# Three-direction selective-scan layer, cosine-feature attention block and mixture-of-experts layer

A Trainium2 kernel in Tile, and a series of changes to it. Each change is traced through the code, then its result is given.

The kernel runs a selective scan over each image in three token orders, then attention whose queries and keys are the same cosine features, then a routed expert layer. Generators wrapped in `Pace` are stepped between attention rounds, so scan, opening and closing work is traced among the attention matmuls. In `loop`, `scores` multiplies 32-partition row groups of a key chunk and a query block into "s" PSUM tiles, ScalarE writes their exponentials into "e" tiles, and `values` accumulates them into one "acc" bank per turn. With `mirror`, the diagonal chunk is computed only as "top", "odd" and "even" rounds, and `turned` transposes the blocks above the diagonal to supply those below it. Slots of each tag are reused in order of first write, and the framework orders every reuse and every cross-engine dependency.

## The inputs

The reference program's inputs, by name, type and shape:

~~~text
x: float32 [4, 64, 64, 128]
L0_conv_in_proj_w: float32 [512, 128]
L0_conv_conv_w: float32 [256, 4]
L0_conv_conv_b: float32 [256]
L0_conv_x_proj_w: float32 [40, 256]
L0_conv_dt_proj_w: float32 [256, 8]
L0_conv_dt_proj_b: float32 [256]
L0_conv_A_log: float32 [256, 16]
L0_conv_D: float32 [256]
L0_conv_conv_w_b: float32 [256, 4]
L0_conv_conv_b_b: float32 [256]
L0_conv_x_proj_w_b: float32 [40, 256]
L0_conv_dt_proj_w_b: float32 [256, 8]
L0_conv_dt_proj_b_b: float32 [256]
L0_conv_A_log_b: float32 [256, 16]
L0_conv_D_b: float32 [256]
L0_conv_conv_w_s: float32 [256, 4]
L0_conv_conv_b_s: float32 [256]
L0_conv_x_proj_w_s: float32 [40, 256]
L0_conv_dt_proj_w_s: float32 [256, 8]
L0_conv_dt_proj_b_s: float32 [256]
L0_conv_A_log_s: float32 [256, 16]
L0_conv_D_s: float32 [256]
L0_conv_out_proj_w: float32 [128, 256]
L1_attn_rx_theta: float32 [8]
L1_attn_ry_theta: float32 [8]
L1_attn_w_comb: float32 [128, 128]
L1_attn_b_comb: float32 [128]
L1_attn_w1: float32 [512, 8]
L1_attn_b1: float32 [512]
L1_attn_w2: float32 [128, 512]
L1_attn_b2: float32 [128]
L1_attn_g1: float32 [128]
L1_attn_beta1: float32 [128]
L1_attn_g2: float32 [128]
L1_attn_beta2: float32 [128]
L1_ffn_gate_w: float32 [64, 128]
L1_ffn_gate_b: float32 [64]
L1_ffn_weight1: float32 [64, 129, 512]
L1_ffn_weight2: float32 [64, 513, 128]
~~~

## The kernel

This version passes the check below. Parts that the changes do not touch are left out, as marked.

~~~python
from contextlib import ExitStack
from itertools import chain
import math
import numpy as np
import concourse.bacc as bacc
import concourse.bass as bass
import concourse.tile as tile
from concourse import bass_utils, mybir
from concourse.masks import make_identity
F32 = mybir.dt.float32
AF = mybir.ActivationFunctionType
ALU = mybir.AluOpType
PSUM = bass.MemoryType.PSUM
P = 128
C = 128
L = 4096
NT = L // P
DI = 256
NS = 16
R = 8
SLICES = 16
BANKS = 5
ORDERS = {0: (0, 1, 2), 1: (1, 2, 0)}
T = 1024
NC = L // T
NS2 = NS // 2
NB = DI // 8
B_ROW, C_ROW, X_ROWS = 8, 40, 104
H, D, FFN = 16, 8, 512
VW = 9
VJ = 60
QB = 512
F32R = mybir.dt.float32r
HIGH = 0xFFFFF000
TWO_PI_HI = 6.28125
TWO_PI_LO = 2.0 * math.pi - TWO_PI_HI
ROUND = 1.5 * 2.0**23
E = 64
TOP = 8
GE = 4
def rstd_of(nc, out, var, eps_col, exponent_col):
    nc.gpsimd.tensor_tensor(out, var, eps_col.to_broadcast(list(var.shape)), ALU.add)
    nc.gpsimd.tensor_tensor(out, out, exponent_col.to_broadcast(list(var.shape)), ALU.pow)
def column(nc, pool, value, tag):
    t = pool.tile([P, 1], F32, tag=tag, name=tag)
    nc.vector.memset(t, value)
    return t
def cosine(nc, out, a, turns, half_pi):
    nc.vector.tensor_scalar(turns, a, 1.0 / (2.0 * math.pi), ROUND, ALU.mult, ALU.add)
    nc.vector.tensor_scalar_sub(turns, turns, ROUND)
    nc.vector.scalar_tensor_tensor(a, turns, -TWO_PI_HI, a, ALU.mult, ALU.add)
    nc.vector.scalar_tensor_tensor(a, turns, -TWO_PI_LO, a, ALU.mult, ALU.add)
    nc.scalar.activation(a, a, AF.Abs)
    nc.scalar.activation(out, a, AF.Sin, bias=half_pi[: a.shape[0]], scale=-1.0)
def norm_tokens(nc, pool, out, src, eps, mhalf, tag):
    n = src.shape[1]
    stats = pool.tile([P, n, 6], F32, tag="ln_stats", name=f"st_{tag}")
    mv = pool.tile([P, n, 2], F32, tag="ln_mv", name=f"mv_{tag}")
    rstd = pool.tile([P, n], F32, tag="ln_rstd", name=f"rs_{tag}")
# ... lines 60 to 67 left out
PE = "pe"
WAIT = "wait"
def flow(pieces, width, apart):
    pieces, active = iter(pieces), []
    more = True
    while more or active:
# ... lines 74 to 79 left out
        for a in list(active):
# ... lines 81 to 84 left out
            a[1] += a[2] is not WAIT
def turned(nc, a, turns, bias=None):
    if bias:
        nc.scalar.activation(turns, a, AF.Identity, scale=1.0 / (2.0 * math.pi), bias=bias[0])
        nc.scalar.activation(turns, turns, AF.Identity, bias=bias[1])
    else:
        nc.vector.tensor_scalar(turns, a, 1.0 / (2.0 * math.pi), ROUND, ALU.mult, ALU.add)
        nc.vector.tensor_scalar_sub(turns, turns, ROUND)
    nc.vector.scalar_tensor_tensor(a, turns, -TWO_PI_HI, a, ALU.mult, ALU.add)
    nc.vector.scalar_tensor_tensor(a, turns, -TWO_PI_LO, a, ALU.mult, ALU.add)
    if bias:
        nc.scalar.activation(a, a, AF.Abs)
    else:
        nc.vector.scalar_tensor_tensor(a, a, -1.0, a, ALU.mult, ALU.max)
class Bank:
    def __init__(self, pool, n):
        self.pool, self.free = pool, n
    def grab(self, name):
        assert self.free
        self.free -= 1
        return self.pool.tile([P, 512], F32, tag="bank", name=name)
    def take(self, name):
        yield PE
        while not self.free:
            yield PE
        return self.grab(name)
    def leave(self):
        self.free += 1
def scan_weights(nc, const, load, load_ps, ident, in_proj_w, out_proj_w, dirs):
    w_z = const["fill"].tile([P, DI], F32, name="w_z")
    w_out = const["all"].tile([P, 2, C], F32, name="w_out")
    w_in = load.tile([P, 4, C], F32, tag="w_in", name="raw_in")
    nc.sync.dma_start(out=w_in, in_=in_proj_w.rearrange("(k p) c -> p k c", p=P))
    ps = load_ps.tile([P, 512], F32, tag="ps", name="ps_in")
# ... lines 119 to 121 left out
    raw = load.tile([P, DI], F32, tag="raw", name="raw_out")
    nc.sync.dma_start(out=raw, in_=out_proj_w)
    ps = load_ps.tile([P, 512], F32, tag="ps", name="ps_out")
# ... lines 125 to 128 left out
    for i, d in enumerate(dirs):
        w = {}
        raw = load.tile([R + 2 * NS, DI], F32, tag="raw", name=f"raw_x{i}")
        nc.sync.dma_start(out=raw, in_=d["x_proj_w"])
        w["x"] = const["fill"].tile([P, 2, X_ROWS], F32, name=f"w_x{i}")
        nc.gpsimd.memset(w["x"], 0.0)
        for m in range(2):
            ps = load_ps.tile([P, 512], F32, tag="ps", name=f"ps_x{i}_{m}")
# ... lines 137 to 140 left out
        raw = load.tile([P, 2, X_ROWS], F32, tag="raw_dt", name=f"raw_dt{i}")
# ... lines 142 to 145 left out
        w["dt"] = const["fill"].tile([X_ROWS, 2, P], F32, name=f"w_dt{i}")
        ps = load_ps.tile([P, 512], F32, tag="ps", name=f"ps_dt{i}")
# ... lines 148 to 150 left out
        for name in ("conv_b", "dt_proj_b"):
            w[name] = const["fill"].tile([P, 2], F32, name=f"{name}{i}")
            nc.scalar.dma_start(out=w[name], in_=d[name].rearrange("(m p) -> p m", p=P))
        w["D"] = const["all"].tile([P, DI // 32], F32, name=f"D{i}")
        for g in range(4):
            nc.scalar.dma_start(out=w["D"][32 * g : 32 * g + 32], in_=d["D"].rearrange("(k p) -> p k", p=32))
        taps = load.tile([P, 2, 4], F32, tag="taps", name=f"taps{i}")
        nc.scalar.dma_start(out=taps, in_=d["conv_w"].rearrange("(m p) k -> p m k", p=P))
        w["conv"] = const["fill"].tile([P, 4, DI], F32, name=f"conv{i}")
        for k in range(4):
            ps = load_ps.tile([P, 512], F32, tag="ps", name=f"ps_cv{i}_{k}")
            for m in range(2):
                cut = load.tile([P, C], F32, tag="cut", name=f"cut{i}_{k}_{m}")
# ... lines 164 to 167 left out
    for i, w in enumerate(ws):
        w["A"] = const["all"].tile([P, 2, NB // 2], F32, name=f"A{i}")
    return w_z, w_out, ws
def orders(b):
    return ORDERS[min(b, 1)]
def early(b, order, c):
    return b == 0 or (b == 1 and order == orders(b)[0] and c < 2)
def decays(nc, dirs, ws, inputs):
    while 0 not in inputs.normed:
        yield WAIT
    for d, w in zip(dirs, ws):
        a_log = d["A_log"].rearrange("(k d) (q n) -> d q n k", d=16, n=NS2)
        for c in range(16):
            for q in range(2):
                nc.sync.dma_start(out=w["A"][c * NS2 : (c + 1) * NS2, q, :], in_=a_log[c, q])
    yield
class Inputs:
    def __init__(self, tc, ctx, x, w_z, ws, cols, dram, ident):
        nc = self.nc = tc.nc
        self.x, self.w_z, self.ws, self.cols, self.dram, self.ident = x, w_z, ws, cols, dram, ident
        const = ctx.enter_context(tc.tile_pool(name="i_const", bufs=1))
        self.big = ctx.enter_context(tc.tile_pool(name="i_big", bufs=1))
        self.piece = ctx.enter_context(tc.tile_pool(name="i_piece", bufs=1))
        self.small = ctx.enter_context(tc.tile_pool(name="i_small", bufs=2))
        self.ps = ctx.enter_context(tc.tile_pool(name="i_ps", bufs=BANKS, space=PSUM))
        group = const.tile([P, 32, 4], F32, name="group")
# ... lines 194 to 205 left out
    def banks(self, n, name):
        while self.held + n > BANKS:
            yield WAIT
        self.held += n
        return [self.ps.tile([P, 512], F32, tag="a", name=f"{name}_{i}") for i in range(n)]
    def bank(self, name):
        return (yield from self.banks(1, name))[0]
    def leave(self):
        self.held -= 1
    def pieces(self, images):
        for b in images:
            self.sz[b] = self.dram.tile([DI, L], F32, name=f"d_sz_{b}")
# ... lines 218 to 226 left out
    def norm(self, b):
# ... lines 228 to 232 left out
        xn = self.big.tile([P, L + 6], F32, tag="xn", name=f"xn_{b}")
        nc.gpsimd.memset(xn[:, 0:3], 0.0)
        nc.gpsimd.memset(xn[:, L + 3 :], 0.0)
        stats = self.small.tile([P, L // 512, 6], F32, tag="stats", name=f"stats_{b}")
        def bring(g):
            x_g = self.piece.tile([P, 8, C], F32, tag="x_g", bufs=2, name=f"x_{b}_{g}")
            nc.sync.dma_start(out=x_g, in_=xin[:, g * 8 : g * 8 + 8, :])
            return x_g
# ... lines 241 to 262 left out
        mv = self.small.tile([P, 2], F32, tag="mv", name=f"mv_{b}")
        nc.vector.bn_aggr(mv, stats.rearrange("p g s -> p (g s)"))
        gm = self.small.tile([P, 4], F32, tag="gm", name=f"gms_{b}")
# ... lines 266 to 284 left out
    def slices(self, b):
        nc, xn = self.nc, self.normed[b]
        xs = self.big.tile([P, L + 3], F32, tag="xs", name=f"xs_{b}")
# ... lines 288 to 295 left out
    def gate(self, b, g):
        nc, xn = self.nc, self.normed[b]
        s_g = self.piece.tile([P, 2, T], F32, tag="u", bufs=2, name=f"z_{b}_{g}")
# ... lines 299 to 315 left out
    def of_chunk(self, b, order, c):
# ... lines 317 to 320 left out
        made = {
            "delta": self.dram.tile([DI, T], F32, name=f"d_delta_{key}"),
            "du": self.dram.tile([DI, T], F32, name=f"d_du_{key}"),
            "u": self.dram.tile([DI, T], F32, name=f"d_u_{key}"),
            "bc": self.dram.tile([2, NS, T], F32, name=f"d_bc_{key}"),
        }
        def keep(name, t):
            nc.sync.dma_start(out=made[name].rearrange("(m p) t -> p m t", p=P), in_=t)
        def reads(k, g):
            at = c * T + g * 512
            if order == 1:
                end = L + 6 - at - k
                return src[:, end - 512 : end][:, ::-1]
            return src[:, at + k : at + k + 512]
        halves = [slice(g * 512, (g + 1) * 512) for g in range(T // 512)]
        u = self.piece.tile([P, 2, T], F32, tag="u", bufs=2, name=f"u_{key}")
# ... lines 337 to 350 left out
        xd = self.piece.tile([X_ROWS, T], F32, tag="xd", name=f"xds_{key}")
# ... lines 352 to 360 left out
        r = self.piece.tile([P, 2, T], F32, tag="r", name=f"r_{key}")
# ... lines 362 to 390 left out
class Scans:
    AHEAD = 2
    def __init__(self, tc, ctx, ws, ident, bank, dram):
        nc = self.nc = tc.nc
        self.ws, self.bank, self.dram = ws, bank, dram
        const = ctx.enter_context(tc.tile_pool(name="s_const", side="right", bufs=1))
        self.rows = ctx.enter_context(tc.tile_pool(name="s_rows", side="right", bufs=2))
        self.deep = ctx.enter_context(tc.tile_pool(name="s_deep", side="right", bufs=3))
        self.small = ctx.enter_context(tc.tile_pool(name="s_small", side="right", bufs=2))
        self.sel = const.tile([P, 2, 32], F32, name="sel")
# ... lines 401 to 408 left out
    def of_image(self, b, made, alone=False):
        nc = self.nc
        self.steps[b] = self.stored[b] = 0
        for order in range(1, 3):
            self.sums[b, order] = self.dram.tile([DI, L], F32, name=f"d_y_{b}_{order}")
        for c in range(NC):
            self.sums[b, 0, c] = self.dram.tile([DI, T], F32, name=f"d_y_{b}_0_{c}")
# ... lines 416 to 418 left out
        def rows_of(order, c, q):
            for i, name in enumerate(("B", "C")):
                if alone and 2 * (c % 2) + q == 3:
                    t = self.lone.tile([P, T], F32, tag=name, name=f"{name}{q}_{b}_{order}_{c}")
                else:
                    t = self.rows.tile([P, T], F32, tag=name, bufs=3, name=f"{name}{q}_{b}_{order}_{c}")
# ... lines 425 to 429 left out
            if c < NC - 1:
                ends[order, c] = self.small.tile([P, NB], F32, tag="ends", name=f"ends_{b}_{order}_{c}")
        def load(s):
# ... lines 433 to 438 left out
            for name, bufs in (("delta", 3), ("du", 4)):
                t = self.deep.tile([P, T], F32, tag=name, bufs=bufs, name=f"{name}_{b}_{s}")
# ... lines 441 to 444 left out
            if j == 0:
                u = self.rows.tile([P, T // 4], F32, tag="u", bufs=3, name=f"us_{b}_{s}")
# ... lines 447 to 449 left out
        def exp(s):
            order, c, k, j = steps[s]
            t = tiles["delta", s]
            if j % 2 == 0:
                tag, bufs = ("dB", 3) if alone else ("dA", 2)
                tiles["delta", s] = self.deep.tile([P, T], F32, tag=tag, bufs=bufs, name=f"dA_{b}_{s}")
            A = self.ws[order]["A"][:, j % 2, 2 * k + j // 2].unsqueeze(1)
            nc.scalar.activation(tiles["delta", s], t, AF.Exp, scale=A)
        def inputs(s):
            order, c, k, j = steps[s]
            du = tiles["du", s]
            if alone:
                tiles["du", s] = self.ps.tile([P, T], F32, tag="dB", name=f"dB_{b}_{s}")
            elif j % 2 == 0:
                tiles["du", s] = self.deep.tile([P, T], F32, tag="dB", bufs=3, name=f"dB_{b}_{s}")
            nc.vector.tensor_mul(tiles["du", s], du, spread[order, c, "B", j % 2])
        def step(s):
# ... lines 467 to 470 left out
            h = self.deep.tile([P, T], F32, tag=tag, bufs=2, name=f"h_{b}_{s}")
# ... lines 472 to 475 left out
            if alone:
                if s + 1 < n:
                    inputs(s + 1)
                tiles["du", s] = self.lone.tile([P, T], F32, tag="hC", bufs=6, name=f"hC_{b}_{s}")
# ... lines 480 to 485 left out
        def product(s):
            order, c, k, j = steps[s]
            part, turn = divmod(4 * k + j - 8, 3)
            later = orders(b)[orders(b).index(order) + 1 :]
            chunk = (b, order, c + 1) if c + 1 < NC else (b, later[0], 0) if later else (b + 1, orders(b + 1)[0], 0)
            if part < 0 or turn == 1 or chunk not in made or early(*chunk):
                return
            of, m, at = made[chunk], part // 4, part % 4 * (T // 4)
            cut = slice(m * P, (m + 1) * P), slice(at, at + T // 4)
            if turn == 0:
                for name in ("delta", "u"):
                    t = self.extra.tile([P, T // 4], F32, tag=f"x_{name}", name=f"x_{name}_{b}_{s}")
                    nc.sync.dma_start(out=t, in_=of[name][cut])
                    tiles["x", name] = t
            else:
                t, u = tiles.pop(("x", "delta")), tiles.pop(("x", "u"))
                nc.vector.tensor_mul(t, t, u)
                nc.gpsimd.dma_start(out=of["du"][cut], in_=t)
        def total(s, y):
            order, c, k, j = steps[s]
            hC = tiles.pop(("du", s))
            for g in range(4):
                nc.tensor.matmul(
                    y[32 * g : 32 * g + 32, : T // 4], self.sel[:, j // 2, :], hC[:, 256 * g : 256 * g + 256],
                    start=(j == 0), stop=(j == 3),
                )
        def out(s, y):
            order, c, k, j = steps[s]
            u = tiles.pop(("u", s - 3))
            o = self.rows.tile([P, T // 4], F32, tag="o", name=f"o_{b}_{s}")
# ... lines 516 to 545 left out
        def have(s):
            while (b,) + steps[s][:2] not in made:
                yield
# ... lines 549 to 560 left out
        def sums(s):
            if s % 4 in (1, 2):
                first = s // 4 * 4 - 4 + (0 if s % 4 == 1 else 2)
                total(first, y)
                total(first + 1, y)
        def finish(s, y):
            out(s, y)
            self.bank.leave()
        for s in range(n):
# ... lines 570 to 572 left out
            if turn == 1:
                while not self.bank.free:
                    self.did.add("wait")
                    yield
                y = self.bank.grab(f"y_{b}_{s}")
# ... lines 578 to 597 left out
        while not self.bank.free:
            self.did.add("wait")
            yield
        y = self.bank.grab(f"y_{b}_{n}")
# ... lines 602 to 608 left out
class Attention:
    def __init__(self, tc, ctx, w, gate, cols, ident, bank, dram, t1, w_out, scans, sz, x):
# ... lines 611 to 614 left out
        const = ctx.enter_context(tc.tile_pool(name="a_const", bufs=1))
        self.half_pi = column(nc, const, math.pi / 2.0, "a_half_pi")
        def rows(name, n):
            t = const.tile([P, n], F32, name=f"bc_{name}")
            nc.scalar.dma_start(out=t, in_=w[name].partition_broadcast(P))
            return t
        self.theta = rows("rx_theta", D)
        self.bc = {k: rows(k, C) for k in ("b_comb", "b2", "g1", "beta1", "g2", "beta2")}
        self.b1 = const.tile([P, 4], F32, name="b1")
        nc.scalar.dma_start(out=self.b1, in_=w["b1"].rearrange("(f p) -> p f", p=P))
        self.cos_ry = const.tile([D, 3], F32, name="cos_ry")
        nc.scalar.dma_start(out=self.cos_ry[:, 0:1], in_=w["ry_theta"].unsqueeze(1))
        cosine(nc, self.cos_ry[:, 2:3], self.cos_ry[:, 0:1], self.cos_ry[:, 1:2], self.half_pi)
        self.w_comb = const.tile([P, C], F32, name="w_comb")
        self.w1 = const.tile([D, FFN], F32, name="w1")
        self.w2 = const.tile([P, 4, C], F32, name="w2")
        self.gate = const.tile([P, E], F32, name="gate")
        self.gate_b = const.tile([2 * E, 1], F32, name="gate_b")
        for k in range(2):
            nc.scalar.dma_start(out=self.gate_b[k * E : (k + 1) * E], in_=gate_b.unsqueeze(1))
        with tc.tile_pool(name="a_load", bufs=1) as load, tc.tile_pool(
            name="a_load_ps", bufs=2, space=PSUM
        ) as load_ps:
            raw = load.tile([P, C], F32, name="raw_comb")
            nc.sync.dma_start(out=raw, in_=w["w_comb"])
            ps = load_ps.tile([P, 512], F32, tag="ps", name="ps_comb")
            nc.tensor.transpose(ps[:, :C], raw, ident)
            nc.vector.tensor_copy(self.w_comb, ps[:, :C])
            raw = load.tile([P, 4, D], F32, name="raw_w1")
            nc.sync.dma_start(out=raw, in_=w["w1"].rearrange("(f p) d -> p f d", p=P))
            ps = load_ps.tile([P, 512], F32, tag="ps", name="ps_w1")
# ... lines 646 to 648 left out
            raw = load.tile([P, FFN], F32, name="raw_w2")
            nc.sync.dma_start(out=raw, in_=w["w2"])
            ps = load_ps.tile([P, 512], F32, tag="ps", name="ps_w2")
# ... lines 652 to 654 left out
            raw = load.tile([E, C], F32, name="raw_gate")
            nc.scalar.dma_start(out=raw, in_=gate_w)
            ps = load_ps.tile([P, 512], F32, tag="ps", name="ps_gate")
            nc.tensor.transpose(ps[:, :E], raw, ident[:E, :E])
            nc.vector.tensor_copy(self.gate, ps[:, :E])
        self.small = ctx.enter_context(tc.tile_pool(name="a_small", bufs=2))
# ... lines 661 to 664 left out
    def begin(self, loop):
        tc = self.tc
        self.pieces_of(loop, 2)
        self.big = loop.enter_context(tc.tile_pool(name="a_big", bufs=1))
        self.mid = loop.enter_context(tc.tile_pool(name="a_mid", bufs=2))
        self.exps = loop.enter_context(tc.tile_pool(name="a_exps", bufs=5))
        self.ps_s = loop.enter_context(tc.tile_pool(name="a_ps_s", bufs=3, space=PSUM))
        self.ps_o = loop.enter_context(tc.tile_pool(name="a_ps_o", bufs=1, space=PSUM))
    def pieces_of(self, ctx, n, ahead=2, opening=True):
        nc, self.ahead = self.nc, ahead
        self.one = ctx.enter_context(self.tc.tile_pool(name=f"a_one{n}", bufs=1))
        self.n, self.hidden = n, 0
        self.values = []
        for i in range(2 if opening else 0):
            v_g = self.one.tile([P, 4, 4, VJ], F32, tag=f"v_g{i}", name=f"v_g{n}_{i}")
            nc.gpsimd.memset(v_g, 0.0)
            heads = v_g[:, :, :, : 4 * VW].rearrange("p j t (k e) -> p j t k e", e=VW)
            for j in range(4):
                nc.gpsimd.memset(heads[:, j, :, :, D], 1.0)
            self.values.append((v_g, [heads[:, j, :, :, :D] for j in range(4)]))
    def piece(self, shape, tag, name):
        return self.one.tile(shape, F32, tag=tag, bufs=self.n, name=name)
    def tokens(self, b, g, angles):
# ... lines 688 to 691 left out
        c, part = divmod(g, T // 512)
        while self.scans.stored[b] < min(8 * (2 * NC + c + 1) + 2, 8 * 3 * NC):
            yield WAIT
        srcs = [(self.sums[b, 1], cut), (self.sums[b, 2], cut), (self.sums[b, 0, c], slice(part * 512, part * 512 + 512))]
# ... lines 696 to 698 left out
        for m in range(2):
            rows = slice(m * P, (m + 1) * P)
            parts = []
            for i, (src, cols) in enumerate(srcs + [(self.sz[b], cut)]):
                tag, bufs = ("y0", 2 * self.n) if i == 0 else (f"p{i - 1}", self.ahead)
                t = self.one.tile([P, 512], F32, tag=tag, bufs=bufs, name=f"y{i}_{b}_{g}_{m}")
# ... lines 705 to 708 left out
            y = parts[0]
            for t, op in zip(parts[1:], (ALU.add, ALU.add, ALU.mult)):
                nc.vector.tensor_tensor(y, y, t, op)
            ys.append(y)
# ... lines 713 to 739 left out
    def pause(self):
        if self.cut:
            yield PE
    def settle(self, n=1):
        for _ in range(n * self.lag):
            yield
    def norm(self, out, src, name):
        nc = self.nc
        stats = self.small.tile([P, 4, 6], F32, tag="ln_stats", name=f"st_{name}")
        mv = self.small.tile([P, 4, 2], F32, tag="ln_mv", name=f"mv_{name}")
        rstd = self.small.tile([P, 4], F32, tag="ln_rstd", name=f"rs_{name}")
# ... lines 751 to 760 left out
    def opening(self, b):
        self.u[b] = self.dram.tile([P, NT, C], F32, name=f"d_un_{b}")
        self.v[b] = self.dram.tile([P, 4, NT, VJ], F32, name=f"d_v_{b}")
        self.q[b] = self.dram.tile([H, 6, D, L], F32, name=f"d_q_{b}")
        self.angled[b] = 0
        angles, parts = [], []
        for half in range(2):
            angles.append(self.one.tile([P, 4, 512], F32, tag="h", bufs=self.n - 1, name=f"ang_{b}_{half}"))
# ... lines 769 to 772 left out
    def heads(self, b, half, angles):
        while self.angled[b] < 4 * half + 4:
            yield WAIT
        for _ in range(4 if self.n == 2 else 1):
            yield
        self.nc.scalar.activation(angles, angles, AF.Sin, bias=self.half_pi, scale=-1.0)
        yield
        yield
        yield from flow((self.rings(b, g, angles[:, g % 4, :]) for g in range(4 * half, 4 * half + 4)), 2, 2)
# ... lines 782 to 813 left out
    def loop(self, b, beside, by_block=False, mirror=False):
        nc = self.nc
        self.cut = by_block
        self.context[b] = self.dram.tile([P, L], F32, name=f"d_ctx_{b}")
        self.total[b] = self.dram.tile([L // QB, H, QB], F32, name=f"d_sum_{b}")
        self.whole[b] = 0
        turns = [(j, qb) for j in range(4) for qb in range(L // QB)]
        if by_block:
            turns.sort(key=lambda turn: turn[1])
        queries, keys, weights, es, accs, later = {}, {}, {}, {}, {}, {}
        rounds, chunks, held, mirrors = [], [], {}, []
        for j, qb in turns:
            order = [qb] + [g for g in range(NT // 4) if g != qb] if mirror else range(NT // 4)
            base = len(chunks)
            chunks += [(j, g) for g in order]
            turn = [(j, qb, base + x // 4, x % 4) for x in range(NT)]
            if mirror:
                own, turn = [(j, qb, base, kind) for kind in ("top", "odd", "even")], turn[4:]
                turn = own[:1] + turn[:9] + own[1:2] + turn[9:18] + own[2:] + turn[18:]
            rounds += turn
        per = len(rounds) // len(turns)
        def halves(to, j, cut, first):
            src = self.q[b].rearrange("(k j) x d t -> j k (x d) t", j=4)[j]
            nc.sync.dma_start(out=to, in_=src[:, first * D : (first + 4) * D, cut])
        def fetch(at):
            if at >= len(chunks):
                return
            j, g = chunks[at]
            if held.get(g) != j:
                held[g] = j
                keys[g] = self.big.tile([P, QB], F32, tag="keys", bufs=10, name=f"key_{b}_{at}")
                halves(keys[g], j, slice(g * QB, (g + 1) * QB), 0)
                weights[g] = self.big.tile([P, 4, VJ], F32, tag="values", bufs=10, name=f"val_{b}_{at}")
                nc.sync.dma_start(out=weights[g], in_=self.v[b][:, j, g * 4 : g * 4 + 4, :])
            keys[f"{at}"], weights[f"{at}"] = keys[g], weights[g]
        def masked(j, qb):
            t = self.mid.tile([P, QB], F32, tag="qm", name=f"qm_{b}_{j}_{qb}")
            halves(t, j, slice(qb * QB, (qb + 1) * QB), 2)
            queries[j, qb] = t
        def product(to, at, kind, k, cut):
            rows = slice(32 * k, 32 * k + 32)
            key = keys[f"{at}"][rows, kind * P : kind * P + P]
            nc.tensor.matmul(
                to, key.bitcast(F32R), queries[rounds[self.at][:2]][rows, cut].bitcast(F32R), start=True, stop=True,
            )
        def scores(i):
            j, qb, at, kind = rounds[i]
            self.at, es[i] = i, []
            for pair in range(2):
                s_ps = self.ps_s.tile([P, 2, QB], F32, tag="s", name=f"s_{b}_{i}_{pair}")
                for k in range(2):
                    if kind == "odd":
                        product(s_ps[:, k, :384], at, 1, 2 * pair + k, slice(128, 512))
                        product(s_ps[:, k, 384:], at, 3, 2 * pair + k, slice(384, 512))
                    elif kind == "even":
                        product(s_ps[:, k, :256], at, 2, 2 * pair + k, slice(256, 512))
                    else:
                        product(s_ps[:, k, :], at, 0 if kind == "top" else kind, 2 * pair + k, slice(0, 512))
                e = self.exps.tile([P, 2, QB], F32, tag="e", name=f"e_{b}_{i}_{pair}")
                wide = slice(0, 256 if kind == "even" else 512)
                nc.scalar.activation(e[:, :, wide], s_ps[:, :, wide], AF.Exp, scale=1.0 / math.sqrt(D))
                es[i].append(e)
        def add(j, qb, at, kc, k, cut, e, start=False, stop=False):
            v = weights[f"{at}"][:, kc, :]
            nc.tensor.matmul(
                accs[j, qb][32 * k : 32 * k + 32, cut], v[:, k * VW : k * VW + 32], e, start=start, stop=stop,
            )
        def values(i):
            j, qb, at, kind = rounds[i]
            if i % per == 0:
                accs[j, qb] = self.ps_o.tile([P, QB], F32, tag="acc", name=f"acc_{b}_{j}_{qb}")
            for k in range(4):
                if kind == "even":
                    add(j, qb, at, 2, k, slice(256, 512), es[i][k // 2][:, k % 2, :256])
                elif kind == "odd":
                    add(j, qb, at, 1, k, slice(128, 512), es[i][k // 2][:, k % 2, :384])
                else:
                    kc = 0 if kind == "top" else kind
                    add(j, qb, at, kc, k, slice(0, 512), es[i][k // 2][:, k % 2, :], i % per == 0, i % per == per - 1)
            if kind == "odd":
                for k in range(4):
                    add(j, qb, at, 3, k, slice(384, 512), es[i][k // 2][:, k % 2, 384:])
            if kind == "top":
                turned(i, [(0, 1), (0, 2)])
                mirrors.append((i, [(0, 3)]))
            elif kind == "odd":
                turned(i, [(1, 2), (1, 3)])
            elif kind == "even":
                turned(i, [(2, 3)])
            if i not in (m[0] for m in mirrors):
                del es[i]
        def block_of(i, r, c, k):
            return es[i][k // 2][:, k % 2, (c - r) * P : (c - r) * P + P]
        def turned(i, blocks):
            j, qb, at, _ = rounds[i]
            n = len(blocks)
            ps = self.ps_s.tile([P, 2, QB], F32, tag="s", name=f"t_{b}_{i}_{blocks[0][1]}")
            for x, (r, c) in enumerate(blocks):
                for k in range(4):
                    nc.tensor.transpose(ps[:, x, k * P : k * P + P], block_of(i, r, c, k), self.ident)
            m = self.mid.tile([P, 2, 4, P], F32, tag="mirror", bufs=1, name=f"m_{b}_{i}_{blocks[0][1]}")
            nc.vector.tensor_copy(m[:, :n].rearrange("p x k t -> p x (k t)"), ps[:, :n])
            def added():
                for x, (r, c) in enumerate(blocks):
                    for k in range(4):
                        add(j, qb, at, c, k, slice(r * P, r * P + P), m[:, x, k, :])
            waiting.append(added)
        waiting = []
        def sums(j, qb, i):
            av = self.mid.tile([P, QB], F32, tag="av", bufs=1, name=f"av_{b}_{j}_{qb}")
            (nc.vector.tensor_copy if by_block else nc.scalar.copy)(av, accs.pop((j, qb)))
            cut = slice(qb * QB, (qb + 1) * QB)
            def store():
                for k in range(4):
                    h = 4 * k + j
                    nc.gpsimd.dma_start(
                        out=self.context[b][h * D : h * D + D, cut], in_=av[32 * k : 32 * k + D, :]
                    )
                nc.gpsimd.dma_start(
                    out=self.total[b][qb].rearrange("(k j) t -> j k t", j=4)[j], in_=av[D::32, :]
                )
                if by_block and j == 3:
                    self.whole[b] = qb + 1
            later[i + 3] = store
        masked(*turns[0])
# ... lines 939 to 941 left out
        seen = -1
        for i, (j, qb, at, kind) in enumerate(rounds):
            if at > seen:
                seen = at
# ... lines 946 to 948 left out
            if i % per == per - 12 and i + 12 < len(rounds):
                masked(*rounds[i + 12][:2])
            if i in later:
                later.pop(i)()
            while waiting:
                waiting.pop()()
            for of, blocks in mirrors:
                turned(of, blocks)
                del es[of]
            mirrors.clear()
            beside(i)
            values(i)
            if i % per == per - 1:
                sums(j, qb, i)
        for i in sorted(later):
            later[i]()
        self.whole[b] = L // QB
    def after(self, b, gs=range(L // QB), to=None):
        nc, blocks = self.nc, slice(gs[0], gs[-1] + 1)
        tiles = self.t1[b].rearrange("(t p) c -> p t c", p=P)
        mid = self.dram.tile([P, NT, C], F32, name=f"d_x1_{b}_{gs[0]}")
        share = self.dram.tile([len(gs), H, QB], F32, name=f"d_share_{b}_{gs[0]}")
        if b not in self.t2:
            self.t2[b] = self.dram.tile([P, NT, C], F32, name=f"d_t2_{b}")
            self.xn[b] = self.dram.tile([P, NT, C], F32, name=f"d_xn_{b}")
            self.logits[b] = self.dram.tile([E, L], F32, name=f"d_lg_{b}")
# ... lines 975 to 977 left out
        z = self.small.tile([P, NT, D], F32, tag="z", bufs=1, name=f"z_{b}_{gs[0]}")
        def spread(name):
            return self.bc[name].unsqueeze(1).to_broadcast([P, 4, C])
        def flat(t):
            return t.rearrange("p t c -> p (t c)")
        def shares():
            def rows(t):
                return t.rearrange("q h t -> (q h t)").rearrange("(p t) -> p t", p=P)
# ... lines 986 to 1026 left out
        def second(g):
# ... lines 1028 to 1047 left out
            h = self.one.tile([P, 4, 512], F32, tag="h", bufs=max(1, self.n - 1), name=f"h_{b}_{g}")
# ... lines 1049 to 1116 left out
        def cosines():
            turns = self.small.tile([P, NT, D], F32, tag="zturns", bufs=1, name=f"zturn_{b}_{gs[0]}")
            zs, turns = (t[:, 4 * gs[0] : 4 * blocks.stop, :] for t in (z, turns))
            turned(nc, zs, turns)
            for _ in range(4 if self.n == 2 else 0):
                yield
            nc.scalar.activation(zs, zs, AF.Sin, bias=self.half_pi, scale=-1.0)
            yield
            yield
# ... lines 1126 to 1129 left out
DEEP = 12
class Experts:
    def __init__(self, tc, ctx, ident, weight1, weight2, block, nb):
        nc = self.nc = tc.nc
        self.tc, self.ident, self.weight1, self.weight2, self.block, self.nb = tc, ident, weight1, weight2, block, nb
        self.const = const = ctx.enter_context(tc.tile_pool(name="e_const", bufs=1, side="right"))
        self.some = ctx.enter_context(tc.tile_pool(name="e_some", bufs=2, side="right"))
        self.bias_2 = const.tile([P, C], F32, name="bias_2")
        for k in range(2):
            nc.scalar.dma_start(out=self.bias_2[k * E : (k + 1) * E], in_=weight2[:, FFN, :])
        self.bias_1 = const.tile([P, 4, E], F32, name="bias_1")
        self.chosen = [const.tile([P, L], F32, name=f"chosen_{j}") for j in range(nb // 2)]
        self.pooled = const.tile([P, E, 32], F32, name="pooled")
        nc.gpsimd.memset(self.pooled, 0.0)
        self.share = const.tile([P, nb // 2], F32, name="share")
        self.diagonal = const.tile([P, nb // 2, E], F32, name="diagonal")
        self.found, self.ahead, self.rooms = {}, [], 0
    def biases(self):
        nc, bank = self.nc, self.block.bank
        raw = self.some.tile([E, FFN], F32, tag="x", bufs=4, name="raw_bias")
        nc.sync.dma_start(out=raw, in_=self.weight1[:, C, :])
        yield
        cut = self.some.tile([E, 4, P], F32, tag="x", bufs=4, name="bias_cut")
# ... lines 1153 to 1161 left out
    def search(self, images, blocks):
        nc = self.nc
        rows = slice(images[0] % 2 * E, images[-1] % 2 * E + E)
        prob = self.const.tile([P, L], F32, tag="prob", name=f"prob_{images[0]}")
        best = self.some.tile([P, TOP + QB], F32, tag="best", bufs=1, name=f"best_{images[0]}")
        self.found[images] = rows, prob, best
        while self.block.closed[images[-1]] < blocks:
            yield WAIT
        for b in images:
            own = slice(b % 2 * E, b % 2 * E + E)
            nc.sync.dma_start(out=prob[own, : blocks * QB], in_=self.block.logits[b][:, : blocks * QB])
        yield
        nc.vector.max(out=best[rows, :TOP], in_=prob[rows, : blocks * QB])
        yield
    def rest(self, images, blocks):
        rows, prob, best = self.found[images]
        return prob[rows, blocks * QB :], best[rows, TOP : TOP + L - blocks * QB]
    def choice(self, images, blocks):
        nc, some, key = self.nc, self.some, images[0]
        rows, prob, best = self.found[images]
        top = some.tile([P, TOP], F32, tag="top", name=f"top_{key}")[rows]
# ... lines 1183 to 1186 left out
        low = some.tile([P, 1], F32, tag="low", name=f"low_{key}")[rows]
# ... lines 1188 to 1190 left out
        total = some.tile([P, NC], F32, tag="total", name=f"total_{key}")[rows]
# ... lines 1192 to 1208 left out
    def pool(self, b, g):
        nc, bank, rows = self.nc, self.block.bank, slice(b % 2 * E, b % 2 * E + E)
        x = self.some.tile([P, 4, C], F32, tag="x", bufs=4, name=f"x_{b}_{g}")
# ... lines 1212 to 1221 left out
        wT = self.some.tile([P, 4, E], F32, tag="wT", name=f"wT_{b}_{g}")
# ... lines 1223 to 1236 left out
    def gather(self, images):
        yield from flow((self.pool(b, g) for b in images for g in range(NT // 4)), 2, 3)
    def weights(self, stream, g, by):
        nc, es = self.nc, slice(g * GE, (g + 1) * GE)
        w1 = stream.tile([P, GE, FFN], F32, tag="w1", name=f"w1_{g}")
        by.dma_start(out=w1, in_=self.weight1[es, :C, :].rearrange("e d h -> d e h"))
        w2 = stream.tile([P, GE, 4, C], F32, tag="w2", name=f"w2_{g}")
# ... lines 1244 to 1248 left out
    def answer(self, g, w, o_all, pool):
# ... lines 1250 to 1257 left out
        raw = pool.tile([P, 4, P], F32, tag="raw", name=f"hr_{g}")
# ... lines 1259 to 1265 left out
        h = pool.tile([P, 4, GE, 32], F32, tag="h", name=f"hs_{g}")
# ... lines 1267 to 1283 left out
    def room(self, ctx, n, side="left"):
        self.rooms += 1
        return ctx.enter_context(self.tc.tile_pool(name=f"e_stream{self.rooms}", bufs=n, side=side)), n
    def prefetch(self, room, by):
        pool, n = room
        for _ in range(n):
            self.ahead.append((self.weights(pool, len(self.ahead), by), pool))
    def answers(self, ctx, out):
        nc, tc, bank, nb = self.nc, self.tc, self.block.bank, self.nb
        once = ctx.enter_context(tc.tile_pool(name="e_once", bufs=1))
        pool = ctx.enter_context(tc.tile_pool(name="e_pool", bufs=2))
        deep = ctx.enter_context(tc.tile_pool(name="e_deep", bufs=DEEP))
# ... lines 1296 to 1300 left out
        def bring(i):
            b, g = tokens[i]
            t = deep.tile([P, 4, C], F32, tag="t", name=f"t_{b}_{g}")
            nc.gpsimd.dma_start(out=t, in_=self.block.t2[b][:, g * 4 : g * 4 + 4, :])
            ts[b, g] = t
        o_all = once.tile([P, ng, C], F32, name="o_all")
        def group(g):
            yield from self.answer(g, loaded.pop(g), o_all, pool)
            if g + n < ng:
                loaded[g + n] = self.weights(self.ahead[g % n][1], g + n, nc.sync)
            elif len(ts) < DEEP:
                bring(len(ts))
# ... lines 1313 to 1315 left out
        answers = [once.tile([P, C], F32, name=f"answer_{j}") for j in range(nb // 2)]
        by_image = self.block.dram.tile([nb, E, C], F32, name="d_answers")
# ... lines 1318 to 1350 left out
class Pace:
    def __init__(self, *parts):
        self.parts, self.credit, self.done, self.then = chain(*parts), 0.0, False, None
    def step(self):
        self.credit -= 1
        self.then = next(self.parts, self)
        self.done = self.then is self
    def run(self, share):
        self.credit += share
        while self.credit >= 1 and not self.done:
            self.step()
    def turn(self, share, free):
        self.credit = min(self.credit + share, 3.0)
        while self.credit >= 1 and not self.done and (free or self.then is not PE):
            free = free and self.then is not PE
            self.step()
    def rest(self):
        while not self.done:
            self.run(1.0)
def tile_kernel(tc, ctx, x, in_proj_w, dirs, out_proj_w, attn, gate, weight1, weight2, out):
# ... lines 1371 to 1373 left out
    dram = ctx.enter_context(tc.tile_pool(name="dram", bufs=1, space=bass.MemoryType.DRAM))
    t1 = [dram.tile([L, C], F32, name=f"t1_{b}") for b in range(nb)]
    const = ctx.enter_context(tc.tile_pool(name="const", bufs=1))
    ident = const.tile([P, P], F32, name="ident")
    make_identity(nc, ident)
    cols = column(nc, const, 1e-5, "eps"), column(nc, const, -0.5, "mhalf")
    all_const = ctx.enter_context(tc.tile_pool(name="w_all", bufs=1))
# ... lines 1381 to 1383 left out
    with ExitStack() as fill:
        consts = {"all": all_const, "fill": fill.enter_context(tc.tile_pool(name="w_fill", bufs=1))}
        with tc.tile_pool(name="w_load", bufs=2) as load, tc.tile_pool(
# ... lines 1387 to 1391 left out
        scans.bank = Bank(fill.enter_context(tc.tile_pool(name="s_bank", bufs=1, space=PSUM)), 1)
        scans.lone = fill.enter_context(tc.tile_pool(name="s_lone", bufs=1))
        scans.ps = fill.enter_context(tc.tile_pool(name="s_ps", bufs=1, space=PSUM))
        with tc.manual_schedule():
            first = Pace(decays(nc, dirs, ws, inputs), scans.of_image(0, inputs.made, True))
            others = Pace(flow(inputs.pieces(range(nb)), 2, 10))
            while not first.done:
                others.run(1.4)
                first.run(1.0)
            others.rest()
    bank = scans.bank = Bank(ctx.enter_context(tc.tile_pool(name="bank", bufs=1, space=PSUM)), 1)
    block = Attention(tc, ctx, attn, gate, cols, ident, bank, dram, t1, w_out, scans, inputs.sz, x)
    following = Pace(*(scans.of_image(b, inputs.made) for b in range(1, nb)))
    with ExitStack() as wide:
        block.pieces_of(wide, 4, 6)
        block.bank = Bank(wide.enter_context(tc.tile_pool(name="o_bank", bufs=6, space=PSUM)), 6)
        with tc.manual_schedule():
            opens = Pace(block.opening(0))
            while not opens.done:
                opens.run(1.0)
                following.run(0.15)
    block.bank = bank
    loop = ExitStack()
    block.begin(loop)
    scans.extra = loop.enter_context(tc.tile_pool(name="s_extra", bufs=1))
    with tc.manual_schedule():
        last = Pace()
        n = 3 * NC * NB
        for b in range(nb - 1):
            opens = Pace(block.opening(b + 1))
            def beside(i):
                left = 2.1 * (n + 1 - scans.steps.get(b + 1, 0))
                block.lag = 2 if left > 0.0 else 0
                scans.did.clear()
                following.run(min(1.3, max(0.5, left / max(1, 890 - i))))
                other = opens if last.done else last
                if other.done:
                    return
                slot = left == 0.0 or "exp" in scans.did and "sum" not in scans.did
                if other.then is not PE or not bank.free:
                    other.run(1.0)
                    slot = slot and left > 0.0
                if slot and other.then is PE and bank.free:
                    other.run(1.0)
            block.loop(b, beside)
            while not last.done or not opens.done:
                ready = scans.steps.get(b + 1, 0) > n
                if not last.done or ready:
                    (opens if last.done else last).run(1.0)
                following.run(0.5 if ready else 1.0)
            last = Pace(block.after(b))
        following.rest()
    block.lag = 0
    scanning.close()
    experts = Experts(tc, ctx, ident, weight1, weight2, block, nb)
    experts.prefetch(experts.room(ctx, 1, "right"), nc.gpsimd)
    blocks = L // QB
    pairs = [(b, b + 1) for b in range(0, nb - 2, 2)] + [(nb - 2,), (nb - 1,)]
    with tc.manual_schedule():
        last = Pace(
            last.parts, experts.biases(),
            *(
                part for images in pairs[:-1]
                for part in (experts.search(images, blocks), experts.choice(images, blocks), experts.gather(images))
            ),
            block.after(nb - 1, range(0, 4)), block.after(nb - 1, range(4, 6)), block.after(nb - 1, range(6, blocks - 1)),
            experts.search(pairs[-1], blocks - 1),
        )
        block.loop(nb - 1, lambda i: last.turn(1.55, i % 3 > 0 or i > 804), True, True)
        last.rest()
        block.cut = False
    loop.close()
    with ExitStack() as end:
        block.bank = Bank(end.enter_context(tc.tile_pool(name="end_ps", bufs=7, space=PSUM)), 7)
        with tc.manual_schedule():
            room = experts.room(end, 3)
            with ExitStack() as pieces:
                block.pieces_of(pieces, 1, opening=False)
                closing = block.after(nb - 1, range(blocks - 1, blocks), experts.rest(pairs[-1], blocks - 1))
                for i, _ in enumerate(closing):
                    if i == 2:
# ... lines 1473 to 1480 left out
MAMBA = ("conv_w", "conv_b", "x_proj_w", "dt_proj_w", "dt_proj_b", "A_log", "D")
def tile_layers(tc, w, out):
    x = w["x"].rearrange("b h w c -> b (h w) c")
    dirs = [{k: w[f"L0_conv_{k}{s}"] for k in MAMBA} for s in ("", "_b", "_s")]
    attn = {k[len("L1_attn_") :]: v for k, v in w.items() if k.startswith("L1_attn_")}
    with ExitStack() as ctx:
        tile_kernel(
            tc, ctx, x, w["L0_conv_in_proj_w"], dirs, w["L0_conv_out_proj_w"], attn,
            (w["L1_ffn_gate_w"], w["L1_ffn_gate_b"]), w["L1_ffn_weight1"], w["L1_ffn_weight2"], out,
        )
def kernel(**inputs):
    nc = bacc.Bacc("TRN2", target_bir_lowering=False, num_devices=1)
    arrays, w = {}, {}
    for name, a in inputs.items():
        a = np.ascontiguousarray(a)
        arrays[f"in_{name}_dram"] = a
        w[name] = nc.dram_tensor(
            f"in_{name}_dram", a.shape, mybir.dt.from_np(a.dtype), kind="ExternalInput"
        ).ap()
    shape = inputs["x"].shape
    out = nc.dram_tensor("out_0_dram", shape, F32, kind="ExternalOutput").ap()
# ... lines 1502 to 1506 left out
~~~

## The check

Each version is built for the chip and then run in the instruction-level simulator with its race detector on. The run must end, and the outputs must be finite and agree with the reference within bounds. A version can fail by a data race (a PSUM bank conflict among them), a semaphore race, a deadlock, NaN or inf, wrong values, a read of memory that it has not written, or a refusal by the build. The simulator fills memory that was never written with NaN and refuses most reads of bytes that still belong to an earlier tile. Tile gives a tile its slot at its first write; tiles of one tag take their slots in the order in which the code first writes them, while other ready work may be reordered; a deadlock over slots is found when the kernel is built.

## Change 1, to the kernel above

~~~diff
--- before.py
+++ after.py
@@ -1423,7 +1423,7 @@
                 left = 2.1 * (n + 1 - scans.steps.get(b + 1, 0))
                 block.lag = 2 if left > 0.0 else 0
                 scans.did.clear()
-                following.run(min(1.3, max(0.5, left / max(1, 890 - i))))
+                following.run(min(1.3, max(0.5, left / max(1, 862 - i))))
                 other = opens if last.done else last
                 if other.done:
                     return
@@ -1433,7 +1433,7 @@
                     slot = slot and left > 0.0
                 if slot and other.then is PE and bank.free:
                     other.run(1.0)
-            block.loop(b, beside)
+            block.loop(b, beside, mirror=True)
             while not last.done or not opens.done:
                 ready = scans.steps.get(b + 1, 0) > n
                 if not last.done or ready:
~~~

The change runs the attention loops of all images but the last with `mirror=True`, so each turn computes its own diagonal chunk as "top", "odd" and "even" rounds, and shortens the pacing constant to 862. Two things are to be checked: whether the ten-slot "keys" and "values" rings keep each turn's own chunk until its "even" round, and whether `beside` still drives `following` correctly over the shorter `rounds`.

Without `by_block`, `turns` runs all eight `qb` of one `j` before the next `j`. `fetch` makes tiles only `if held.get(g) != j:`, so each `j` writes eight key and eight value tiles, in the order `g` = 0 to 7. With ten slots, tile (j, g) is followed by (j + 1, g + 2) for `g` below 4.

The last turn of a `j` takes its chunks in the order 7, 0, ..., 6. Its own chunk 7 is used by the rounds at places 0, 10 and 20, and its slot passes on only after its last use. Where a chunk below 4 has a successor, it comes nine chunks after the last read. The own chunk therefore stays through "even".

A turn has 3 + 28 = 31 places, so `rounds` has 992 entries. `n` is 384, so `left` starts no higher than 808.5, and the share is clamped between 0.5 and 1.3; `max(1, 862 - i)` keeps the divisor positive. The `while` after `block.loop`, and then `following.rest()`, step whatever remains. The constant moves only where steps interleave, and both sides test `bank.free`.

Verdict: it passes the check.

Result: the version passed the check.

## Change 2, to the kernel above

~~~diff
--- before.py
+++ after.py
@@ -667,7 +667,7 @@
         self.pieces_of(loop, 2)
         self.big = loop.enter_context(tc.tile_pool(name="a_big", bufs=1))
         self.mid = loop.enter_context(tc.tile_pool(name="a_mid", bufs=2))
-        self.exps = loop.enter_context(tc.tile_pool(name="a_exps", bufs=5))
+        self.exps = loop.enter_context(tc.tile_pool(name="a_exps", bufs=4))
         self.ps_s = loop.enter_context(tc.tile_pool(name="a_ps_s", bufs=3, space=PSUM))
         self.ps_o = loop.enter_context(tc.tile_pool(name="a_ps_o", bufs=1, space=PSUM))
     def pieces_of(self, ctx, n, ahead=2, opening=True):
~~~

The change cuts the `a_exps` pool, which holds the "e" tiles that `scores` writes and `values` and `turned` read, from five slots to four. Two things are to be checked: whether every "e" tile's first write can get a slot while `mirrors` keeps `es[of]` for a later `turned`, and whether the transposes releasing those tiles can get their `ps_s` slot without waiting on that write.

`scores` writes two "e" tiles per round, and `values(i)` ends with `del es[i]` except after "top", when `mirrors` keeps block (0, 3) for the next round. Take the demanding order, with scores one round ahead. Round i + 1 then writes the exponentials of i + 2 while `es[i]` and `es[i + 1]` fill all four slots. Those two writes take the slots of `es[i]` and wait for the (0, 3) transposes. After any other round `es[i]` has been read out, and 2 + 2 tiles fit.

The transposes come later on PE, so what they need decides. First writes of tag "s" run: two tiles for i + 1, the tile for (0, 1) and (0, 2), two for i + 2, then the tile for (0, 3). With three slots the last one follows the tile for (0, 1) and (0, 2), which `nc.vector.tensor_copy` into `m` releases. Ahead of it on PE stand the products of i + 2, whose slots the exponentials of i + 1 release, and `added`, which reads `m`. None needs an exponential of i + 2, so the transposes run and both writes get their slots.

Verdict: it passes the check.

Result: the version passed the check.

## Change 3, to the kernel above

~~~diff
--- before.py
+++ after.py
@@ -884,7 +884,7 @@
                 accs[j, qb] = self.ps_o.tile([P, QB], F32, tag="acc", name=f"acc_{b}_{j}_{qb}")
             for k in range(4):
                 if kind == "even":
-                    add(j, qb, at, 2, k, slice(256, 512), es[i][k // 2][:, k % 2, :256])
+                    add(j, qb, at, 2, k, slice(256, 512), es[i][0][:, k // 2, k % 2 * 256 : k % 2 * 256 + 256])
                 elif kind == "odd":
                     add(j, qb, at, 1, k, slice(128, 512), es[i][k // 2][:, k % 2, :384])
                 else:
@@ -903,6 +903,8 @@
             if i not in (m[0] for m in mirrors):
                 del es[i]
         def block_of(i, r, c, k):
+            if r == 2:
+                return es[i][0][:, k // 2, k % 2 * 256 + 128 : k % 2 * 256 + 256]
             return es[i][k // 2][:, k % 2, (c - r) * P : (c - r) * P + P]
         def turned(i, blocks):
             j, qb, at, _ = rounds[i]
~~~

The change makes `values` and `block_of` read the "even" round's exponentials for all four heads from `es[i][0]`, at 256-column offsets chosen by `k // 2` and `k % 2`. Two things are to be checked: whether `scores` writes each head's "even" exponentials at the columns `values` now reads, and whether the `r == 2` branch of `block_of` returns head `k`'s block (2, 3) to `turned`.

In an "even" round `scores` still runs `for pair in range(2):`. Pair 0 holds heads 0 and 1 in columns 0 to 255 of its two halves, and pair 1 holds heads 2 and 3 in a second tile. `wide` is `slice(0, 256)`, so the exponential writes nothing in columns 256 to 511. `values` now reads `es[i][0][:, k // 2, k % 2 * 256 : k % 2 * 256 + 256]`. Head 0 finds its own data, but head 1 reads half 0, columns 256 to 511, which no instruction wrote in this tile.

The pool has five slots and a round takes two, so those bytes still belong to the second "e" tile of three rounds earlier, and the read is refused. A chip would return those old exponentials and give head 1 wrong sums.

`block_of` repeats the fault: head 1's block (2, 3) is taken from columns 384 to 511, also unwritten. Head 2 has a second fault, since half 1 of `es[i][0]` holds head 1 in columns 0 to 255. The four `add` calls precede `turned(i, [(2, 3)])`, and `k` = 1 precedes `k` = 2, so the unwritten read in `values` is met first.

Verdict: it reads memory that it has not written, or goes out of bounds.

Result: the version read memory that it had not written, or went out of bounds.

~~~text
RuntimeError: Attempt to read data for sbuf tensor e_3_20_0_79316 (id: 14028) accessed memory that's potentially conflicting with
  - e_3_17_1_79275 (line 872, 
~~~

## Change 4, to the kernel above

~~~diff
--- before.py
+++ after.py
@@ -1423,7 +1423,7 @@
                 left = 2.1 * (n + 1 - scans.steps.get(b + 1, 0))
                 block.lag = 2 if left > 0.0 else 0
                 scans.did.clear()
-                following.run(min(1.3, max(0.5, left / max(1, 890 - i))))
+                following.run(min(1.3, max(0.5, left / max(1, 862 - i))))
                 other = opens if last.done else last
                 if other.done:
                     return
@@ -1457,7 +1457,7 @@
             block.after(nb - 1, range(0, 4)), block.after(nb - 1, range(4, 6)), block.after(nb - 1, range(6, blocks - 1)),
             experts.search(pairs[-1], blocks - 1),
         )
-        block.loop(nb - 1, lambda i: last.turn(1.55, i % 3 > 0 or i > 804), True, True)
+        block.loop(nb - 1, lambda i: last.turn(1.5, i % 3 > 0 or i > 830), True)
         last.rest()
         block.cut = False
     loop.close()
~~~

The change runs the last image's attention loop without `mirror`, still by block, and adjusts the pacing constants for `following` and `last`. Two things are to be checked: whether the "keys" and "values" rings serve plain rounds when every turn changes `j`, and whether the parts of `last` that wait on `whole` and `closed` all complete under the new `last.turn` pacing and `last.rest`.

Sorted by `turn[1]`, `turns` begins (0, 0), (1, 0), (2, 0), (3, 0), (0, 1), so `held.get(g) != j` is true at every chunk and 32 × 8 = 256 tiles of each tag are fetched. Without `mirror`, `x // 4` gives chunk `at` the four rounds from 4·at to 4·at + 3, and no later round reads it. `keys[f"{at}"]` holds that tile even after `keys[g]` is replaced. Its slot passes to chunk at + 10, first read at round 4·at + 40, which leaves 36 rounds between the two uses. The ten slots suffice.

`store` sets `self.whole[b] = qb + 1` at `j == 3`, after the stores of the other three `j` of that block. After the rounds, the remaining `later` entries run and `whole` becomes 8. `last.turn` caps its credit at 3.0 and only steps a chain, in which `experts.search(pairs[-1], blocks - 1)` follows the three `block.after` parts covering blocks 0 to 6. `last.rest()` then steps to the end with `whole` complete. For `following`, `max(1, 862 - i)` stays positive, and `following.rest()` finishes it.

Verdict: it passes the check.

Result: the version passed the check.

## Change 5, to the kernel above

~~~diff
--- before.py
+++ after.py
@@ -859,19 +859,20 @@
         def scores(i):
             j, qb, at, kind = rounds[i]
             self.at, es[i] = i, []
-            for pair in range(2):
+            for pair in range(1 if kind == "even" else 2):
                 s_ps = self.ps_s.tile([P, 2, QB], F32, tag="s", name=f"s_{b}_{i}_{pair}")
-                for k in range(2):
-                    if kind == "odd":
-                        product(s_ps[:, k, :384], at, 1, 2 * pair + k, slice(128, 512))
-                        product(s_ps[:, k, 384:], at, 3, 2 * pair + k, slice(384, 512))
-                    elif kind == "even":
-                        product(s_ps[:, k, :256], at, 2, 2 * pair + k, slice(256, 512))
-                    else:
-                        product(s_ps[:, k, :], at, 0 if kind == "top" else kind, 2 * pair + k, slice(0, 512))
+                if kind == "even":
+                    for k in range(4):
+                        product(s_ps[:, k // 2, k % 2 * 256 : k % 2 * 256 + 256], at, 2, k, slice(256, 512))
+                else:
+                    for k in range(2):
+                        if kind == "odd":
+                            product(s_ps[:, k, :384], at, 1, 2 * pair + k, slice(128, 512))
+                            product(s_ps[:, k, 384:], at, 3, 2 * pair + k, slice(384, 512))
+                        else:
+                            product(s_ps[:, k, :], at, 0 if kind == "top" else kind, 2 * pair + k, slice(0, 512))
                 e = self.exps.tile([P, 2, QB], F32, tag="e", name=f"e_{b}_{i}_{pair}")
-                wide = slice(0, 256 if kind == "even" else 512)
-                nc.scalar.activation(e[:, :, wide], s_ps[:, :, wide], AF.Exp, scale=1.0 / math.sqrt(D))
+                nc.scalar.activation(e, s_ps, AF.Exp, scale=1.0 / math.sqrt(D))
                 es[i].append(e)
         def add(j, qb, at, kc, k, cut, e, start=False, stop=False):
             v = weights[f"{at}"][:, kc, :]
@@ -884,7 +885,7 @@
                 accs[j, qb] = self.ps_o.tile([P, QB], F32, tag="acc", name=f"acc_{b}_{j}_{qb}")
             for k in range(4):
                 if kind == "even":
-                    add(j, qb, at, 2, k, slice(256, 512), es[i][k // 2][:, k % 2, :256])
+                    add(j, qb, at, 2, k, slice(256, 512), es[i][0][:, k // 2, k % 2 * 256 : k % 2 * 256 + 256])
                 elif kind == "odd":
                     add(j, qb, at, 1, k, slice(128, 512), es[i][k // 2][:, k % 2, :384])
                 else:
@@ -903,6 +904,8 @@
             if i not in (m[0] for m in mirrors):
                 del es[i]
         def block_of(i, r, c, k):
+            if r == 2:
+                return es[i][0][:, k // 2, k % 2 * 256 + 128 : k % 2 * 256 + 256]
             return es[i][k // 2][:, k % 2, (c - r) * P : (c - r) * P + P]
         def turned(i, blocks):
             j, qb, at, _ = rounds[i]
~~~

The change packs the "even" round's scores for four heads into one `s_ps` tile and one "e" tile, with a single full-width exponential, and re-indexes `values` and `block_of`. Two things are to be checked: whether matmuls of two heads from different row groups may write column halves of one `s_ps` bank, and whether every "even" reader takes head `k` from where `scores` put it.

`product` takes `rows = slice(32 * k, 32 * k + 32)` of the key and query tiles, so each head contracts over 32 partitions in its own row group and writes all 128 output partitions. Each `s_ps[:, x, :]` is 512 fp32, which is one 2 KiB bank. In the "even" branch heads 0 and 1 now write columns 0 to 255 and 256 to 511 of the same bank, and heads 2 and 3 share the other.

The Trainium skill, "TensorE: Matmul & The Clock Gate", states that matmuls in different row groups run concurrently, with starts about 4 ns apart. "PSUM — Partial Sum Buffer" states that two such writes to one bank and quadrant collide, and that software must order them. The calls for `k` = 0 and `k` = 1 are consecutive, with no wait between them. The "odd" branch also writes one bank twice, but from a single head.

The readers agree with the layout. `values` takes head `k` at half `k // 2`, offset `k % 2 * 256`, and `block_of` adds 128 for query tile 3. The four writes fill all 1024 columns before the exponential. The two unordered writes to one bank remain a race, which raises a collision error on a chip.

Verdict: it fails with a data race.

Result: the version failed with a data race.

~~~text
PsumBankConflict: PSUM bank conflict (core 0): PE WRITE(s_3_20_0_79313) and the earlier PE WRITE(s_3_20_0_79313) both use PSUM bank 1, partitions 0-31, and nothing orders them: the earlier instruction is PE instruction #33327 and engine PE is only synchronized with PE instructions through #33314. PSUM collision: two Tensor Engine matmuls from different row tiles (stationary operands at SBUF partitions 0 and 32, tiling mode 32x128) write the same PSUM bank quadrant (partitions 0-127 and 0-127) without ordering. The PE array runs different row tiles of one tiling mode concurrently; on trn2 this is NRT error 1004 (PSUM_COLLISION) at 4 or more fp32 columns per matmul and silently wrong sums at 1-2 columns. Order the two with a semaphore wait, or put them on different banks. (neuron-cc's scheduler fences such pairs, in a pass concourse does not run; Tile serializes the accesses to each PSUM bank.)
[cut]
~~~
